# A change to a kernel

A Trainium2 kernel in raw Bass. Each change is traced through the code before it is run; then its result is given, and at the end why.

## The inputs

From the reference program:

~~~python
kernel_name = 'mk_hybrid_d1_jaxref_r8_621e21'
~~~

The reference program's inputs, by name, type and shape:

~~~text
L0_attn_a_q: float32 [4, 1024, 128]
L0_attn_a_w_qs: float32 [128, 1024]
L0_attn_a_w_ks: float32 [128, 1024]
L0_attn_a_w_vs: float32 [128, 1024]
L0_attn_a_w_rel_pos_k: float32 [192, 1024]
L0_attn_a_rel_embed_bias: float32 [1, 8, 1, 128]
L0_attn_a_rel_pos_bias: float32 [1, 8, 1, 128]
L0_attn_a_w_out: float32 [1024, 128]
L0_attn_a_b_out: float32 [128]
L0_attn_b_Wq: float32 [128, 128]
L0_attn_b_bq: float32 [128]
L0_attn_b_Wk: float32 [128, 8]
L0_attn_b_bk: float32 [8]
L0_attn_b_Wv: float32 [128, 8]
L0_attn_b_bv: float32 [8]
L0_attn_b_Wo: float32 [128, 128]
L0_attn_b_bo: float32 [128]
L0_ffn_Wg: float32 [8, 128]
L0_ffn_W1: float32 [8, 512, 128]
L0_ffn_b1: float32 [8, 512]
L0_ffn_Wo: float32 [128, 256]
L0_ffn_bo: float32 [128]
~~~

## The kernel

This version passes the check below. Parts that the changes do not touch are left out, as marked.

~~~python
import math
from contextlib import ExitStack
import numpy as np
import concourse.bass as bass
from concourse import mybir
from concourse.alu_op_type import AluOpType as ALU
F32 = mybir.dt.float32
F32R = mybir.dt.float32r
BF16 = mybir.dt.bfloat16
U32 = mybir.dt.uint32
ACT = mybir.ActivationFunctionType
AX = mybir.AxisListType.X
B, L, D = 4, 1024, 128
NT = B * L // 128
H, DK = 8, 128
NF = 96
E, FH = 8, 256
HB, DB = 16, 8
EPS_LN = 1e-5
EPS_TOPK = 1e-9
RW = 1152
NSP = 9
NP = 12
AHEAD = 9
NEG = -1e30
class Token:
    def __init__(self, sem=None, value=None):
        self.sem, self.value, self.used = sem, value, sem is not None
class Queue:
    def __init__(self, sem):
        self.sem, self.items = sem, []
    def op(self, emit, *waits):
        flat = []
        for w in waits:
            flat += w if isinstance(w, (list, tuple)) else [w]
        flat = [w for w in flat if w is not None]
        for w in flat:
            w.used = True
        t = Token()
        self.items.append((flat, emit, t))
        return t
    def last(self):
        return [i[2] for i in self.items[-1:]]
    def number(self):
        n = 0
        for _, _, t in self.items:
            if t.sem is None and t.used:
                n += 1
                t.sem, t.value = self.sem, n
# ... lines 50 to 64 left out
    def __init__(self, sem):
        self.sem, self.value = sem, 0
    def start(self, queue, out, in_, *waits):
        self.value += 16
        t = Token(self.sem, self.value)
        queue.op(lambda e: e.dma_start(out, in_).then_inc(self.sem, 16), *waits)
        return t
class Bank:
    def __init__(self, n):
        self.n, self.free = n, None
class Program:
    def __init__(self, nc, dram):
        self.nc, self.dr = nc, dram
        self.ctx = ExitStack()
    def sem(self, name):
        return self.ctx.enter_context(self.nc.semaphore(name))
    def fence(self):
        t = []
        for q in (self.pe, self.act, self.dve, self.pool):
            t += q.last()
        return t + self.dma_tokens
    def dma(self, out, in_, *waits, sem=None):
        if sem is None:
            sem = DmaSem(self.sem(f"dma{self.ndma}"))
            self.ndma += 1
        t = sem.start(self.sp, out, in_, *waits)
        return t
    def build(self):
        nc = self.nc
        with self.ctx:
# ... lines 95 to 98 left out
            self.ps = keep.enter_context(nc.psum_tensor("ps", [128, 8, 512], F32))
            self.x = keep.enter_context(nc.sbuf_tensor("x", [128, NT, 128], F32))
            self.ident = keep.enter_context(nc.sbuf_tensor("ident", [128, 128], F32))
            self.maskq = keep.enter_context(nc.sbuf_tensor("maskq", [128, 512], F32))
            self.iota = keep.enter_context(nc.sbuf_tensor("iota", [128, E], F32))
            self.lowmask = keep.enter_context(nc.sbuf_tensor("lowmask", [128, 2], F32))
            sbp = lambda n, s, d: keep.enter_context(nc.sbuf_tensor("p_" + n, s, d))
            self.xh, self.xl = sbp("xh", [128, B * L], F32R), sbp("xl", [128, B * L], F32R)
            self.xn = sbp("xn", [128, 4, 128], F32)
            self.st, self.mv = sbp("st", [128, 8, 6], F32), sbp("mv", [128, 8, 2], F32)
            self.ve, self.sd, self.rs = (sbp(n, [128, 8], F32) for n in ("ve", "sd", "rs"))
            self.wgh, self.wgl = sbp("wgh", [128, E], F32R), sbp("wgl", [128, E], F32R)
            self.wgs, self.wgr = sbp("wgs", [128, E], F32), sbp("wgr", [128, E], F32)
            self.lg, self.ex, self.v8, self.oht = (sbp(n, [128, 8, E], F32) for n in ("lg", "ex", "v8", "oht"))
            self.i8 = sbp("i8", [128, 8, 8], U32)
            self.if8, self.pv2 = sbp("if8", [128, 8, 2], F32), sbp("pv2", [128, 8, 2], F32)
            self.sm, self.den = sbp("sm", [128, 8], F32), sbp("den", [128, 8], F32)
# ... lines 116 to 143 left out
    def constants(self):
        p = self.pool
        cond = dict(pattern=[[-1, 128]], channel_multiplier=1, base=0)
        a = p.op(lambda e: e.memset(self.ident[:, :], 0.0))
        c = p.op(lambda e: e.memset(self.maskq[:, :], 0.0))
        self.t_ident = p.op(lambda e: e.affine_select(out=self.ident[:, :], in_=self.ident[:, :],
                            compare_op=ALU.not_equal, fill=1.0, **cond), a)
        self.t_mask = p.op(lambda e: e.affine_select(out=self.maskq[:, 384:512], in_=self.maskq[:, 384:512],
                           compare_op=ALU.is_ge, fill=NEG, **cond), c)
        self.t_low = self.dma(self.lowmask[:, :], self.dr["low"])
        self.t_const = p.op(lambda e: e.iota(self.iota[:, :], pattern=[[1, E]], base=0, channel_multiplier=0,
                                             allow_small_or_imprecise_dtypes=True))
    def last_row(self, out, name, *waits, cs=slice(0, E)):
        v = self.dr[name][:, cs]
        return [self.dma(out[0:127, :], bass.AP(v.tensor, v.offset, [[0, 127], [1, cs.stop - cs.start]]), *waits),
                self.dma(out[127:128, :], v[1:2, :], *waits)]
    def split(self, hi, lo, src, *waits, eng=None):
        a = self.act.op(lambda e: e.activation(hi, src, ACT.Copy), *waits)
        b = self.dve.op(lambda e: e.tensor_tensor(lo, src, hi.bitcast(F32), ALU.subtract), a)
        return [a, b]
    def mm3(self, e, out, lh, ll, rh, rl):
        e.matmul(out, lh, rh, start=True, stop=False)
        e.matmul(out, lh, rl, start=False, stop=False)
        return e.matmul(out, ll, rh, start=False, stop=True)
    def norm(self, b, X, ready, one=False):
        x, DV = self.x, self.dve
        h = {}
        def stats():
            for n in range(8):
                t = DV.op(lambda e, n=n: e.bn_stats(self.st[:, n, :], x[:, 8 * b + n, :]), ready() if n == 0 else None)
            for n in range(8):
                t = DV.op(lambda e, n=n: e.bn_aggr(self.mv[:, n, :], self.st[:, n, :]), t)
            t = DV.op(lambda e: e.tensor_scalar(self.ve[:, :], self.mv[:, :, 1], EPS_LN, None, ALU.add), t)
            h["s"] = self.act.op(lambda e: e.activation(self.sd[:, :], self.ve[:, :], ACT.Sqrt), t)
        def scale(half):
            if half == 0:
                h["r"] = DV.op(lambda e: e.reciprocal(self.rs[:, :], self.sd[:, :]), h["s"])
            for k in range(4):
                n = 4 * half + k
                h["x"] = DV.op(lambda e, k=k, n=n: e.tensor_scalar(self.xn[:, k, :], x[:, 8 * b + n, :], self.mv[:, n, 0:1],
                               self.rs[:, n:n + 1], ALU.subtract, ALU.mult), h["r"], self.n_end)
            if one:
                h["x"] = DV.op(lambda e: e.memset(self.xn[:, :, 127:128], 1.0), h["x"])
        def turn(half):
            def emit(e):
                for k in range(4):
                    i = e.transpose(self.ps[:, X.n, 128 * k:128 * k + 128], self.xn[:, k, :], self.ident[:, :])
                return i
            self.n_end = self.pe.op(emit, h["x"], X.free, self.t_ident)
            cs = slice(L * b + 512 * half, L * b + 512 * half + 512)
            r = self.split(self.xh[:, cs], self.xl[:, cs], self.ps[:, X.n, :], self.n_end)
            X.free = r[1]
            if half == 0:
                self.t_xn[b] = [None, None]
            self.t_xn[b][half] = r
        return [(stats, ()), (scale, (0,)), (turn, (0,)), (scale, (1,)), (turn, (1,))]
    def gate(self, b, X):
        DV = self.dve
        h = {}
        lb = self.ps[:, X.n, 0:8 * E].rearrange("p (n e) -> p n e", e=E)
        def bc(v, n):
            y = v[:, :]
            return bass.AP(y.tensor, y.offset, [y.ap[0], [1, 8], [0, n]])
        def logits():
            def emit(e):
                for n in range(8):
                    cs = slice(L * b + 128 * n, L * b + 128 * n + 128)
                    i = self.mm3(e, lb[:, n, :], self.xh[:, cs], self.xl[:, cs], self.wgh[:, :], self.wgl[:, :])
                return i
            p = self.pe.op(emit, self.t_wg, *self.t_xn[b], X.free)
            h["l"] = X.free = DV.op(lambda e: e.tensor_copy(self.lg[:, :, :], lb), p)
        def best():
            for n in range(8):
                t = DV.op(lambda e, n=n: e.max(self.v8[:, n, :], self.lg[:, n, :]), h["l"])
            for n in range(8):
                t = DV.op(lambda e, n=n: e.max_index(self.i8[:, n, :], self.v8[:, n, :], self.lg[:, n, :]), t)
            v = self.v8[:, 0, :]
            top = bass.AP(v.tensor, v.offset, [v.ap[0], [8, 8], [0, E]])
            top2 = bass.AP(v.tensor, v.offset, [v.ap[0], [8, 8], [0, 2]])
            a = DV.op(lambda e: e.tensor_tensor(self.ex[:, :, :], self.lg[:, :, :], top, ALU.subtract), t)
            c = DV.op(lambda e: e.tensor_tensor(self.pv2[:, :, :], self.v8[:, :, 0:2], top2, ALU.subtract))
            h["u"] = DV.op(lambda e: e.tensor_copy(self.if8[:, :, :], self.i8[:, :, 0:2]))
            self.act.op(lambda e: e.activation(self.ex[:, :, :], self.ex[:, :, :], ACT.Exp), a)
            h["e"] = self.act.op(lambda e: e.activation(self.pv2[:, :, :], self.pv2[:, :, :], ACT.Exp), c)
        def share():
            pv, sm, den = self.pv2, self.sm, self.den
            t = DV.op(lambda e: e.reduce_sum(sm[:, :], self.ex[:, :, :], axis=AX), h["e"])
            t = DV.op(lambda e: e.reciprocal(sm[:, :], sm[:, :]), t)
            t = DV.op(lambda e: e.tensor_tensor(pv[:, :, :], pv[:, :, :], bc(sm, 2), ALU.mult), t)
            t = DV.op(lambda e: e.tensor_tensor(den[:, :], pv[:, :, 0], pv[:, :, 1], ALU.add), t)
            t = DV.op(lambda e: e.tensor_scalar(den[:, :], den[:, :], EPS_TOPK, None, ALU.add), t)
            t = DV.op(lambda e: e.reciprocal(den[:, :], den[:, :]), t)
            h["t"] = DV.op(lambda e: e.tensor_tensor(pv[:, :, :], pv[:, :, :], bc(den, 2), ALU.mult), t)
        def combine():
            io = self.iota[:, :]
            iob = bass.AP(io.tensor, io.offset, [io.ap[0], [0, 8], [1, E]])
            cb = self.comb[:, 8 * b:8 * b + 8, :]
            for k, dst in ((0, cb), (1, self.oht[:, :, :])):
                ik, vk = self.if8[:, :, k], self.pv2[:, :, k]
                ib = bass.AP(ik.tensor, ik.offset, [ik.ap[0], [2, 8], [0, E]])
                vb = bass.AP(vk.tensor, vk.offset, [vk.ap[0], [2, 8], [0, E]])
                w = DV.op(lambda e, ib=ib, dst=dst: e.tensor_tensor(dst, iob, ib, ALU.is_equal), h["u"], self.t_const)
                t = DV.op(lambda e, vb=vb, dst=dst: e.tensor_tensor(dst, dst, vb, ALU.mult), w, h["t"])
            t = DV.op(lambda e: e.tensor_tensor(cb, cb, self.oht[:, :, :], ALU.add), t)
            self.t_comb[b] = DV.op(lambda e: e.reduce_sum(self.csum[:, 8 * b:8 * b + 8], cb, axis=AX), t)
        return [(logits, ()), (best, ()), (share, ()), (combine, ())]
    def attention_a(self):
        nc, ps, x, dr = self.nc, self.ps, self.x, self.dr
        PE, AC, DV = self.pe, self.act, self.dve
        c = ExitStack()
        with c:
            sb = lambda n, s, d: c.enter_context(nc.sbuf_tensor("a_" + n, s, d))
            xh, xl = self.xh, self.xl
            fh, fl = sb("fh", [NF, 2048], F32R), sb("fl", [NF, 2048], F32R)
            zh, zl = sb("zh", [NF, 2], F32R), sb("zl", [NF, 2], F32R)
            rh, rl = sb("rh", [128, 2048], F32R), sb("rl", [128, 2048], F32R)
            Kh, Kl = sb("Kh", [128, 2, L], F32R), sb("Kl", [128, 2, L], F32R)
            Vh, Vl = sb("Vh", [128, 2, L], F32R), sb("Vl", [128, 2, L], F32R)
            Qh, Ql = sb("Qh", [128, 2, 2, 512], F32R), sb("Ql", [128, 2, 2, 512], F32R)
            Ph, Pl = sb("Ph", [128, 3, 512], F32R), sb("Pl", [128, 3, 512], F32R)
            osb = sb("osb", [128, 512], F32)
            vth, vtl = sb("vth", [128, 128], F32R), sb("vtl", [128, 128], F32R)
            rt = sb("rt", [128, 2, RW], F32)
            sp = sb("sp", [128, NSP, L], F32)
            wst = sb("wst", [128, 4, 128], F32)
            wh, wl = sb("wh", [128, 2, 4, 128], F32R), sb("wl", [128, 2, 4, 128], F32R)
            gst = sb("gst", [NF, 2, 128], F32)
# ... lines 271 to 277 left out
            scr = nc.dram_tensor("scr", (4, 128, RW), F32, kind="Internal").ap()
            X = Bank(7)
# ... lines 280 to 282 left out
            def bout(b):
                y = bo[:, :]
                t_xb[b] = DV.op(lambda e: e.tensor_tensor(x[:, 8 * b:8 * b + 8, :], x[:, 8 * b:8 * b + 8, :],
                                bass.AP(y.tensor, y.offset, [y.ap[0], [0, 8], [1, 128]]), ALU.add), t_bo)
# ... lines 287 to 294 left out
            SC = float(DK) ** -0.5
            NTI = H * NT
            t_wt, t_wv, t_vt, t_out = {}, {}, [None], {}
            st_free = [[]]
            def weights(h):
                s = h % 2
                free = st_free[0] + [t_out.get(4 * 2 * h - 9)]
                hs = slice(128 * h, 128 * h + 128)
                for k, nme in enumerate(("w_qs", "w_ks", "w_vs")):
                    tw = s_w.start(self.sp, wst[:, k, :], dr[nme][:, hs], *free)
# ... lines 305 to 315 left out
            def valueweights(h, part):
                s, out = h % 2, ps[:, 7, 0:128]
                if part == 0:
                    p = PE.op(lambda e: e.transpose(out, wst[:, 2, :], self.ident[:, :]), t_wv[h], X.free, self.t_ident)
                    st_free[0] = st_free[0] + [p]
                    t_vt[0] = self.split(vth[:, :], vtl[:, :], out, p)
                    X.free = t_vt[0][1]
                else:
                    p = PE.op(lambda e: self.mm3(e, out, vth[:, :], vtl[:, :], wh[:, s, 3, :], wl[:, s, 3, :]),
                              t_vt[0], t_wt[h], X.free)
                    t_wv[h] = self.split(wh[:, s, 2, :], wl[:, s, 2, :], out, p)
                    X.free = t_wv[h][1]
            XB = ps[:, 7, :]
            OB = ps[:, 6, :]
# ... lines 330 to 334 left out
            def relunit(h, u):
                s, cs = h % 2, slice(256 * u, 256 * u + 256)
                g = 0 if u < 4 else 1
                out = ps[:, 7, 0:256]
                def emit(e):
                    i = self.mm3(e, out, gh[:, s, g, :], gl[:, s, g, :], fh[:, cs], fl[:, cs])
                    if u == 3:
                        i = self.mm3(e, ps[:, 7, 256:258], gh[:, s, 2, :], gl[:, s, 2, :], zh[:, :], zl[:, :])
                    return i
                p = PE.op(emit, X.free, t_wt[h], t_fs)
                last = pe_R.get(max(pe_R)) if pe_R else None
                if u == 3:
                    fix = DV.op(lambda e: e.tensor_copy(rv[:, 6:7], ps[:, 7, 257:258]), p)
# ... lines 348 to 350 left out
            def qunit(qd):
                h, s = qd // 8, qd % 2
                cols = slice(512 * (qd % 8), 512 * (qd % 8) + 512)
                p = PE.op(lambda e: self.mm3(e, XB, wh[:, h % 2, 0, :], wl[:, h % 2, 0, :], xh[:, cols], xl[:, cols]),
                          X.free, t_wt[h], self.t_xn[(qd % 8) // 2][qd % 2])
                war = [pe_S.get(4 * qd - 5), pe_R.get(4 * qd - 5)]
                a = [AC.op(lambda e, k=k: e.activation(Qh[:, s, k, :], XB, ACT.Identity, bias=bias[:, k, h:h + 1]),
                           p, war, t_bias) for k in range(2)]
                d = [DV.op(lambda e, k=k: e.scalar_tensor_tensor(Ql[:, s, k, :], XB, bias[:, k, h:h + 1],
                           Qh[:, s, k, :].bitcast(F32), ALU.add, ALU.subtract), a) for k in range(2)]
                t_q[qd] = a + d
                X.free = d[1]
            def kunit(bh, half):
                h, b, s = bh // B, bh % B, bh % 2
                cols = slice(L * b + 512 * half, L * b + 512 * half + 512)
                p = PE.op(lambda e: self.mm3(e, XB, wh[:, h % 2, 1, :], wl[:, h % 2, 1, :], xh[:, cols], xl[:, cols]),
                          X.free, t_wt[h], self.t_xn[b][half])
                o = slice(512 * half, 512 * half + 512)
                r = self.split(Kh[:, s, o], Kl[:, s, o], XB, p, pe_S.get(8 * (bh - 1) - 1))
                t_k.setdefault(bh, []).extend(r)
                X.free = r[1]
            def vunit(bh, half):
                h, b, s = bh // B, bh % B, bh % 2
                def emit(e):
                    for j in range(4):
                        cs = slice(L * b + 512 * half + 128 * j, L * b + 512 * half + 128 * j + 128)
                        i = self.mm3(e, ps[:, 7, 128 * j:128 * j + 128], xh[:, cs], xl[:, cs],
                                     wh[:, h % 2, 2, :], wl[:, h % 2, 2, :])
                    return i
# ... lines 380 to 384 left out
            def rchunk(t, k):
                I, qd, s = t % 8, t // 4, (t // 4) % 2
                qs = slice(128 * (t % 4), 128 * (t % 4) + 128)
                rb = (3 * t + k) % 2
                cs = slice(896 - 128 * I + 384 * k, 896 - 128 * I + 384 * k + 384)
                units = [t_rel[u] for u in range(cs.start // 256, (cs.stop - 1) // 256 + 1)]
                pe_R[t] = PE.op(lambda e: self.mm3(e, ps[:, rb, 0:384], Qh[:, s, 1, qs], Ql[:, s, 1, qs],
                                rh[:, cs], rl[:, cs]), rbank_free[rb], t_q[qd], *units)
                rev.setdefault(t, []).append((pe_R[t], rt[:, t % 2, 384 * k:384 * k + 384], ps[:, rb, 0:384],
                                              [t_wd.get(t - 2)], rb))
            def revac(t, k):
                p, dst, src, war, rb = rev[t][k]
                if k == 1:
                    a = DV.op(lambda e: e.tensor_copy(dst, src), p, war)
                else:
                    a = AC.op(lambda e: e.activation(dst, src, ACT.Copy), p, war)
                rbank_free[rb] = a
                rev[t][k] = a
            def rwrite(t):
                t_wd[t] = s_wr[t % 4].start(self.sp, scr[t % 4, :, :], rt[:, t % 2, :], rev[t], t_rd.get(t - 4))
            def rread(t):
                src = bass.AP(scr.tensor, (t % 4) * 128 * RW + 127, [[RW - 1, 128], [1, L]])
                t_rd[t] = s_rd[t % NSP].start(self.sp, sp[:, t % NSP, :], src, t_wd[t], pe_T.get(((t - NSP) // 4, 7)), t_fs)
            def stile(t):
                bh, qd = t // 8, t // 4
                s, q2 = bh % 2, qd % 2
                qs = slice(128 * (t % 4), 128 * (t % 4) + 128)
                def emit(e):
                    for k in range(2):
                        cs = slice(512 * k, 512 * k + 512)
                        i = self.mm3(e, ps[:, 2 + k, :], Qh[:, q2, 0, qs], Ql[:, q2, 0, qs], Kh[:, s, cs], Kl[:, s, cs])
                    return i
                pe_S[t] = PE.op(emit, s_free[0], t_q[qd], t_k[bh])
                w = sp[:, t % NSP, :]
                t_add[t] = DV.op(lambda e: e.tensor_tensor_reduce(
                    out=w, in0=ps[:, 2:4, :].rearrange("p a n -> p (a n)"), in1=w, scale=-1.0, scalar=3e38,
                    op0=ALU.add, op1=ALU.min, accum_out=nm[:, t % 8:t % 8 + 1]), pe_S[t], t_rd[t], t_exp.get(t - 8))
                s_free[0] = t_add[t]
            def softmax(t):
                w = sp[:, t % NSP, :]
                t_exp[t] = AC.op(lambda e: e.activation(w, w, ACT.Exp, bias=nm[:, t % 8:t % 8 + 1], scale=-1.0,
                                 accum_out=ls[:, t % 16:t % 16 + 1]), t_add[t], t_out.get(t // 4 - 4))
            def tblock(qd, j):
                bank, slot = 4 + j % 2, (8 * qd + j) % 3
                def emit(e):
                    for k in range(4):
                        i = e.transpose(ps[:, bank, 128 * k:128 * k + 128],
                                        sp[:, (4 * qd + k) % NSP, 128 * j:128 * j + 128], self.ident[:, :])
                    return i
                p = PE.op(emit, *[t_exp[4 * qd + k] for k in range(4)], tb_free[j % 2])
                pe_T[qd, j] = p
                a = AC.op(lambda e: e.activation(Ph[:, slot, :], ps[:, bank, :], ACT.Copy), p,
                          pe_PV.get((qd, j - 3) if j > 2 else (qd - 1, j + 5)))
                t_PT[qd, j] = a
            def tlow(qd, j):
                bank, slot = 4 + j % 2, (8 * qd + j) % 3
                a = t_PT[qd, j]
                d = DV.op(lambda e: e.tensor_tensor(Pl[:, slot, :], ps[:, bank, :], Ph[:, slot, :].bitcast(F32),
                          ALU.subtract), a)
                tb_free[j % 2] = d
                t_PT[qd, j] = [a, d]
            def pv(qd, j):
                bh = qd // 2
                s, slot = bh % 2, (8 * qd + j) % 3
                cs = slice(128 * j, 128 * j + 128)
                def emit(e):
                    e.matmul(OB, Vh[:, s, cs], Ph[:, slot, :], start=j == 0, stop=False)
                    e.matmul(OB, Vh[:, s, cs], Pl[:, slot, :], start=False, stop=False)
                    return e.matmul(OB, Vl[:, s, cs], Ph[:, slot, :], start=False, stop=j == 7)
                pe_PV[qd, j] = PE.op(emit, t_PT[qd, j], t_v[bh, j // 4], o_free[0] if j == 0 else None)
                if j == 7:
                    o_free[0] = t_lo[qd] = AC.op(lambda e: e.activation(osb[:, :], OB, ACT.Copy), pe_PV[qd, 7], pe_OUT.get(qd - 1))
            def output(qd):
                def emit(e):
                    for k in range(4):
                        i = e.transpose(ps[:, 7, 128 * k:128 * k + 128], osb[:, 128 * k:128 * k + 128], self.ident[:, :])
                    return i
                pe_OUT[qd] = PE.op(emit, t_lo[qd], X.free)
                c4 = (4 * qd) % 16
                r = DV.op(lambda e: e.reciprocal(rv[:, 0:4], ls[:, c4:c4 + 4]), t_exp[4 * qd + 3], t_out.get(qd - 1))
                for k in range(4):
                    n = 4 * (qd % 8) + k
# ... lines 467 to 479 left out
            qunit(0)
            for half in range(2):
                kunit(0, half)
                vunit(0, half)
            for t in range(3):
                for k in range(3):
                    rchunk(t, k)
                    revac(t, k)
                rwrite(t)
                if t:
                    rread(t - 1)
            REL = {-1: (7,), 1: (6,), 3: (5,), 4: (4, 3), 6: (2,), 8: (1,), 10: (0,)}
            rel_at = {}
            for h in range(1, H):
                for ds, us in REL.items():
                    rel_at.setdefault(8 * (4 * h - 1) + ds, []).extend((h, u) for u in us)
            NQ = NTI // 4
            extra = {}
            for b in range(1, B):
                todo = self.norm(b, X, lambda b=b: self.t_x[b]) + [(bout, (b,))]
                for i, it in enumerate(todo):
                    extra.setdefault(i // 3 if b == 1 else 8 * b - 13 + i, []).append(it)
            for b in range(B - 1):
                todo = self.norm(b, X, lambda b=b: t_out[8 * (H - 1) + 2 * b + 1], True) + self.gate(b, X)
                for i, it in enumerate(todo):
                    extra.setdefault(4 * (8 * (H - 1) + 2 * b + 3) + 1 + i, []).append(it)
            for s in range(NTI + 6):
                kq, qd, bh, p = s % 4, s // 4, s // 8, s // 4 - 1
                live, ahead, tlive = s < NTI, s + 3 < NTI, 0 <= p < NQ
                ja, jb = 2 * kq, 2 * kq + 1
                if live and s % 32 == 8 and s // 32 + 1 < H:
                    weights(s // 32 + 1)
                if live and s % 32 in (10, 12) and s // 32 + 1 < H:
                    valueweights(s // 32 + 1, s % 32 // 2 - 5)
                if live:
                    stile(s)
                if tlive:
                    tblock(p, ja)
                if kq == 0 and 0 < p <= NQ:
                    pv(p - 1, 7)
                if ahead:
                    rchunk(s + 3, 0)
                    revac(s + 3, 0)
                if live:
                    softmax(s)
                if tlive:
                    tlow(p, ja)
# ... lines 527 to 550 left out
                if tlive:
                    tlow(p, jb)
                    pv(p, ja)
                for h, u in rel_at.get(s, ()):
                    relunit(h, u)
                for f, a in extra.get(s, ()):
                    f(*a)
            self.t_res = [t_out[8 * (H - 1) + 2 * b + 1] for b in range(B)]
            self.dma_tokens = list(t_wd.values())[-4:] + list(t_rd.values())[-4:]
    def ffn(self, last):
        nc, ps, x, dr = self.nc, self.ps, self.x, self.dr
        PE, AC, DV = self.pe, self.act, self.dve
        f0 = self.fence()
        PO = self.pool
        tag = "g_" if last else "f_"
        xh, xl, comb, csum = self.xh, self.xl, self.comb, self.csum
        c = ExitStack()
        with c:
            sb = lambda n, s, d: c.enter_context(nc.sbuf_tensor(tag + n, s, d))
# ... lines 570 to 580 left out
            tw = [[self.dma(wst[:, k, :], w1[:, k, :], f0)] +
                  self.last_row(wr[:, k, :], "w1r", f0, cs=slice(512 * k, 512 * k + 512)) for k in range(E)]
            to = self.dma(ost[:, :, :], dr["wo_f"].rearrange("(k p) d -> p k d", p=128), f0)
            tb = self.dma(bo[:, :], bass.AP(dr["bo_f"].tensor, 0, [[0, 128], [1, 128]]), f0)
            t_w = []
            for k in range(E):
                d = DV.op(lambda e, k=k: e.tensor_tensor(wst[:, k, :], wst[:, k, :], wr[:, k, :], ALU.subtract), tw[k])
                t_w.append(self.split(Wh[:, k, :], Wl[:, k, :], wst[:, k, :], d, f0))
            t_o = self.split(oh[:, :, :], ol[:, :, :], ost[:, :, :], to)
            hb_free, sig_free, acc_t = [f0] * 4, [None] * 4, {}
            gt_t, tr_free, th_free = [None] * 4, [f0, f0], [None, None]
            acc2_t, merged = {}, {}
            Y, X = Bank(6), Bank(7)
            Y.free = X.free = f0
            def merge(n):
                s = n % 2
                merged[n] = acc_t[n] = DV.op(lambda e: e.tensor_tensor(acc[:, s, :], acc[:, s, :], acc2[:, s, :], ALU.add),
                                             acc_t[n], acc2_t[n])
            def finish(n):
                s = n % 2
                bank = 4 + s
                def tr(e):
                    for k in range(2):
                        i = e.transpose(ps[:, bank, 128 * k:128 * k + 128], acc[:, s, 128 * k:128 * k + 128], self.ident[:, :])
                    return i
                p = PE.op(tr, acc_t[n], tr_free[s])
                r = self.split(th[:, s, :], tl[:, s, :], ps[:, bank, 0:256], p, th_free[s])
                tr_free[s] = r[1]
                acc_t[n] = p
                return s, r
            def project(n, s, r):
                yb = ps[:, 6, 0:128]
                def emit(e):
                    for k in range(2):
                        cs = slice(128 * k, 128 * k + 128)
                        e.matmul(yb, th[:, s, cs], oh[:, k, :], start=k == 0, stop=False)
                        e.matmul(yb, th[:, s, cs], ol[:, k, :], start=False, stop=False)
                        i = e.matmul(yb, tl[:, s, cs], oh[:, k, :], start=False, stop=k == 1)
                    return i
# ... lines 620 to 631 left out
            for i, (n, k) in enumerate(units):
# ... lines 633 to 638 left out
                def emit(e, hb=hb, cs=cs, k=k):
                    e.matmul(hb, xh[:, cs], Wh[:, k, :], start=True, stop=False)
                    e.matmul(hb, xh[:, cs], Wl[:, k, :], start=False, stop=False)
                    return e.matmul(hb, xl[:, cs], Wh[:, k, :], start=False, stop=True)
                p = PE.op(emit, hb_free[i % 4], t_w[k], t_in[b][(n % 8) // 4])
                a = AC.op(lambda e, i=i, hb=hb: e.activation(sig[:, i % 4, :], hb[:, FH:512], ACT.Sigmoid), p, sig_free[i % 4])
                s, first = n % 2, k < 2
                dst = (acc, acc2)[k][:, s, :] if first else gt[:, i % 4, :]
                d = DV.op(lambda e, i=i, hb=hb, n=n, k=k, dst=dst: e.scalar_tensor_tensor(
                    dst, hb[:, 0:FH], comb[:, n, k:k + 1], sig[:, i % 4, :], ALU.mult, ALU.mult),
                    a, self.t_comb[b], (acc_t.get(n - 2), merged.get(n - 2))[k] if first else gt_t[i % 4])
                hb_free[i % 4] = sig_free[i % 4] = d
                if first:
                    (acc_t, acc2_t)[k][n] = d
                elif k in (2, 4):
                    acc_t[n] = gt_t[i % 4] = DV.op(lambda e, i=i, s=s: e.tensor_tensor(
                        acc[:, s, :], acc[:, s, :], gt[:, i % 4, :], ALU.add), d, acc_t[n])
                else:
                    acc2_t[n] = gt_t[i % 4] = PO.op(lambda e, i=i, s=s: e.tensor_tensor(
                        acc2[:, s, :], acc2[:, s, :], gt[:, i % 4, :], ALU.add), d, acc2_t[n])
# ... lines 659 to 675 left out
    def attention_b(self):
        nc, ps, x, dr = self.nc, self.ps, self.x, self.dr
        PE, AC, DV = self.pe, self.act, self.dve
        f0 = self.fence()
        c = ExitStack()
        with c:
            sb = lambda n, s, d: c.enter_context(nc.sbuf_tensor("b_" + n, s, d))
# ... lines 683 to 689 left out
            Q = sb("Q", [128, 2, 4, L], F32R)
            y = sb("y", [128, 2, 512], F32)
            yh = sb("yh", [128, 2, 512], F32R)
            yk = sb("yk", [128, 2, 512], F32R)
            K = sb("K", [128, 2, 4, L], F32R)
            V = sb("V", [128, 2, 8, 32], F32)
# ... lines 696 to 699 left out
            NM = sb("NM", [128, 8, 4, 32], F32)
            P = sb("P", [128, NP, 512], F32)
            os_ = sb("os", [128, 2, 512], F32)
            rl = sb("rl", [128, 2, 4, 4], F32)
            ao = sb("ao", [128, 2, 8, 128], F32)
# ... lines 705 to 714 left out
            t_bq = DV.op(lambda e: e.tensor_scalar(bq[:, 0:4], bq[:, 0:4], RS8, None, ALU.mult), tb)
            t_k0 = self.pool.op(lambda e: e.memset(K[:, :, :, :].bitcast(F32), 0.0), f0)
            t_m0 = DV.op(lambda e: e.memset(mx[:, :, :, :, :], NEG * 10), f0)
            pre = [t_w, t_v, t_bq, tb2, t_nm0, t_v0, t_m0]
            pre = [t for p in pre for t in (p if isinstance(p, list) else [p])]
            t_xb = {}
            def bout(b):
                v = bvo[:, 8:136]
                t_xb[b] = DV.op(lambda e: e.tensor_tensor(x[:, 8 * b:8 * b + 8, :], x[:, 8 * b:8 * b + 8, :],
                                bass.AP(v.tensor, v.offset, [v.ap[0], [0, 8], [1, 128]]), ALU.add), tb2, self.t_res[b])
            XB = ps[:, 7, :]
            X = Bank(7)
            X.free = f0
            st = dict(o=f0)
            mfree, sfree, pfree = [f0] * 3, [f0] * 3, [None] * NP
            yfree, osfree, ahfree = [None, None], [None, None], [None, None]
            nmx = [0]
            nst = [0]
            npr = [0]
            nyy = [0]
            last_S, last_PV, last_AO = {}, {}, {}
            t_qk, t_q2, t_V, t_K = {}, {}, {}, {}
            hold = {"nm": None, "pv": None, ("mx", 0): None, ("mx", 1): None}
            def proj(b, g, half):
                cs = slice(L * b + 512 * half, L * b + 512 * half + 512)
                os = slice(512 * half, 512 * half + 512)
                p = PE.op(lambda e: self.mm3(e, XB, wh[:, g, :], wl[:, g, :], xh[:, cs], xl[:, cs]),
                          X.free, pre, self.t_xn[b][half])
                k = nyy[0] % 2
                nyy[0] += 1
                d = AC.op(lambda e: e.activation(y[:, k, :], XB, ACT.Identity, bias=bq[:, g:g + 1],
                          scale=RS8 if g < 4 else 1.0), p, yfree[k])
                X.free = d
                a = AC.op(lambda e: e.activation(yh[:, k, :], y[:, k, :], ACT.Copy), d)
                m = 0 if g < 4 else 1
                dst = Q[:, b % 2, g, os] if g < 4 else yk[:, half, :]
                yfree[k] = DV.op(lambda e: e.scalar_tensor_tensor(dst, yh[:, k, :].bitcast(F32), self.lowmask[:, m:m + 1],
                                 y[:, k, :], ALU.mult, ALU.add), a, last_S.get(b - 2) if g < 4 else t_K.get((b - 1, half)),
                                 self.t_low)
                t = [yfree[k]]
                if g == 4:
                    t = [AC.op(lambda e, q=q: e.activation(K[32 * q:32 * q + 32, b % 2, q, os],
                         yk[32 * q:32 * q + 32, half, :].bitcast(F32), ACT.Copy), yfree[k], last_S.get(b - 2), t_k0) for q in range(4)]
                    t_K[b, half] = t[-1]
                t_qk.setdefault((b, g), []).extend(t[-1:])
            def values(b):
                def emit(e):
                    for j in range(8):
                        cs = slice(L * b + 128 * j, L * b + 128 * j + 128)
                        i = self.mm3(e, ps[:, 7, 8 * j:8 * j + 8], xh[:, cs], xl[:, cs], vh[:, :], vl[:, :])
                    return i
                p = PE.op(emit, X.free, *self.t_xn[b])
                bv = bvo[:, 0:8]
                t_V[b] = DV.op(lambda e: e.tensor_tensor(V[:, b % 2, :, 0:8], ps[:, 7, 0:64].rearrange("p (j d) -> p j d", d=8),
                               bass.AP(bv.tensor, bv.offset, [bv.ap[0], [0, 8], [1, 8]]), ALU.add), p, pre, last_PV.get(b - 2))
                X.free = t_V[b]
            def maximum(b, g, I, q, part):
                k = nmx[0] % 3
                nmx[0] += 1
                w = min(512, 128 * (I + 1) - 512 * part)
                diag = I // 4 == part
                def emit(e):
                    return e.matmul(ps[:, k, 0:w], Q[:, b % 2, g, 128 * I:128 * I + 128],
                                    K[:, b % 2, q, 512 * part:512 * part + w], start=True, stop=True)
                p = PE.op(emit, mfree[k], t_qk[b, g], t_qk[b, 4])
                to = mx[:, g % 2, I, q, part:part + 1]
                if diag:
                    mfree[k] = DV.op(lambda e: e.tensor_tensor_reduce(
                        out=junk[:, k, 0:w], in0=ps[:, k, 0:w], in1=self.maskq[:, 512 - w:512], scale=1.0, scalar=-3e38,
                        op0=ALU.add, op1=ALU.max, accum_out=to), p, hold["mx", g % 2], t_m0, self.t_mask)
                else:
                    mfree[k] = DV.op(lambda e: e.reduce_max(to, ps[:, k, 0:w], axis=AX), p, hold["mx", g % 2], t_m0)
            def shift(b, g):
                t = DV.op(lambda e: e.tensor_tensor(m4[:, :, :], mx[:, g % 2, :, :, 0], mx[:, g % 2, :, :, 1], ALU.max), *mfree)
                hold["mx", g % 2] = t
                th = DV.op(lambda e: e.tensor_scalar(m4h[:, :, :], m4[:, :, :], -1.0, None, ALU.mult), t)
                t1 = DV.op(lambda e: e.tensor_copy(NM[:, :, :, 24], m4h[:, :, :].bitcast(F32)), th, hold["nm"], t_nm0)
                t2 = DV.op(lambda e: e.scalar_tensor_tensor(NM[:, :, :, 25], m4[:, :, :], -1.0, m4h[:, :, :].bitcast(F32),
                           ALU.mult, ALU.subtract), th)
                hold["t"] = [t1, t2]
            def shift2(b, g, half):
                def tr(e):
                    for k in range(4):
                        i = e.transpose(ps[:, 7, 128 * k:128 * k + 128],
                                        NM[:, 4 * half + k, :, :].rearrange("p q r -> p (q r)"), self.ident[:, :])
                    return i
                hold["nm"] = PE.op(tr, hold["t"], X.free)
                os = slice(512 * half, 512 * half + 512)
                X.free = DV.op(lambda e: e.tensor_tensor(Q[:, b % 2, g, os], XB, Q[:, b % 2, g, os].bitcast(F32), ALU.add),
                                hold["nm"])
                t_q2.setdefault((b, g), []).append(X.free)
            def scores(b, g, ch, J, q):
                off = max(0, 128 * (J - 4 * ch))
# ... lines 808 to 811 left out
                def emit(e):
                    return e.matmul(ps[:, k, off:512], K[:, b % 2, q, 128 * J:128 * J + 128],
                                    Q[:, b % 2, g, 512 * ch + off:512 * ch + 512], start=True, stop=True)
                p = PE.op(emit, sfree[k - 3], t_q2[b, g][ch])
                last_S[b] = p
                sfree[k - 3] = AC.op(lambda e: e.activation(P[:, pt, off:512], ps[:, k, off:512], ACT.Exp), p, pfree[pt])
                t = sfree[k - 3]
                if diag:
                    t = self.pool.op(lambda e: e.affine_select(out=P[:, pt, off:off + 128], in_=P[:, pt, off:off + 128],
                                     compare_op=ALU.is_ge, fill=0.0, pattern=[[1, 128]], channel_multiplier=-1, base=0), t)
                return pt, t
            def weighted(b, g, ch, J, pts):
                off = max(0, 128 * (J - 4 * ch))
                def emit(e):
                    for q in range(4):
                        i = e.matmul(ps[32 * q:32 * q + 32, 6, off:512], V[:, b % 2, J, :], P[:, pts[q][0], off:512],
                                     start=J == 4 * ch + 3, stop=J == 0, skip_group_check=True)
                    return i
                p = PE.op(emit, [t for _, t in pts], t_V[b], st["o"] if J == 4 * ch + 3 else None)
                for pt, _ in pts:
                    pfree[pt] = p
                hold["pv"] = last_PV[b] = p
            def normal1(b, g, ch):
                a = AC.op(lambda e: e.activation(os_[:, ch, :], ps[:, 6, :], ACT.Copy), hold["pv"], osfree[ch])
                st["o"] = a
                hold["os", b, g, ch] = a
            def normal2(b, g, ch):
                def tr(e):
                    for t in range(4):
                        i = e.transpose(ps[:, 7, 128 * t:128 * t + 128], os_[:, ch, 128 * t:128 * t + 128], self.ident[:, :])
                    return i
                osfree[ch] = PE.op(tr, hold["os", b, g, ch], X.free)
                v = ps[:, 7, :].rearrange("p (t q r) -> p t q r", t=4, q=4)
                d = DV.op(lambda e: e.reciprocal(rl[:, ch, :, :], v[:, :, :, 8]), osfree[ch])
                rk = rl[:, ch, :, :]
                rb = bass.AP(rk.tensor, rk.offset, [rk.ap[0], [4, 4], [1, 4], [0, 8]])
                dst = ao[:, b % 2, 4 * ch:4 * ch + 4, 32 * g:32 * g + 32].rearrange("p t (q d) -> p t q d", q=4)
                X.free = DV.op(lambda e: e.tensor_tensor(dst, v[:, :, :, 0:8], rb, ALU.mult), d, last_AO.get(b - 2))
                hold["ao", b] = X.free
            def out1(b, half):
                def tr(e):
                    for k in range(4):
                        i = e.transpose(ps[:, 7, 128 * k:128 * k + 128], ao[:, b % 2, 4 * half + k, :], self.ident[:, :])
                    return i
                p = PE.op(tr, X.free, hold["ao", b])
                last_AO[b] = p
                hold["oh", half] = self.split(ah[:, half, :], al[:, half, :], XB, p, ahfree[half])
                X.free = hold["oh", half][1]
            def out2(b, half):
                def emit(e):
                    for k in range(4):
                        cs = slice(128 * k, 128 * k + 128)
                        i = self.mm3(e, ps[:, 7, cs], ah[:, half, cs], al[:, half, cs], wh[:, 5, :], wl[:, 5, :])
                    return i
                p = PE.op(emit, hold["oh", half], X.free)
                ahfree[half] = p
                n0 = 8 * b + 4 * half
                X.free = DV.op(lambda e: e.tensor_tensor(x[:, n0:n0 + 4, :], XB.rearrange("p (k d) -> p k d", k=4),
                                x[:, n0:n0 + 4, :], ALU.add), p, t_xb[b])
                t_end[b] = X.free
            def spread(many, few, start=0):
                r, at = list(many[:start]), 0
                rest = many[start:]
                for i, m in enumerate(rest):
                    r.append(m)
                    upto = len(few) * (i + 1) // len(rest)
                    r += few[at:upto]
                    at = upto
                return r
            def first(b):
                return [(proj, (b, k, half)) for k in (4, 0) for half in range(2)] + [(values, (b,))]
            def prepare(n):
                if n > 15:
                    return []
                b, g = n // 4, n % 4
                m = [(maximum, (b, g, I, q, part)) for I in range(7, -1, -1) for q in range(4) for part in range(1 + I // 4)]
                p = [(proj, (b, g + 1, half)) for half in range(2)] if g < 3 else first(b + 1) if b + 1 < B else []
                return spread(m[:32], p) + m[32:]
            def chain(n):
                b, g = n // 4, n % 4
                m = prepare(n + 1)[:AHEAD]
                k = AHEAD // 3
                return m[:k] + [(shift, (b, g))] + m[k:2 * k] + [(shift2, (b, g, 0))] + m[2 * k:] + [(shift2, (b, g, 1))]
            def cost(f, a):
                if f is maximum:
                    return 65 + min(512, 128 * (a[2] + 1) - 512 * a[4])
                return {proj: 660, shift: 600, shift2: 660, weighted: 0}.get(f, 500)
            def finish(n):
                b, g = n // 4, n % 4
                r, prev, pts = [], [], {}
                price, pw = [], 0
                def sc(ch, J, q):
                    pts.setdefault((ch, J), []).append(scores(b, g, ch, J, q))
                for ch in range(2):
                    for J in range(4 * ch + 3, -1, -1):
                        w = 512 - max(0, 128 * (J - 4 * ch))
                        r += [(sc, (ch, J, q)) for q in range(3)] + prev + [(sc, (ch, J, 3))]
                        price += [0.5 * w + 54] * 3 + [1.67 * pw] * len(prev) + [0.5 * w + 54]
                        pw = w
                        prev = [(lambda ch, J: weighted(b, g, ch, J, pts[ch, J]), (ch, J))]
                        if J == 0:
                            prev.append((normal1, (b, g, ch)))
                return r, prev, price
            for f, a in first(0) + prepare(0) + chain(0):
                f(*a)
            late, tail = self.norm(B - 1, X, lambda: self.t_res[B - 1]) + [(bout, (b,)) for b in range(B)], []
            t_end = [None] * B
            for n in range(16):
# ... lines 920 to 926 left out
                price.insert(k, 0)
                side = prepare(n + 1)[AHEAD:] + chain(n + 1) if n < 15 else []
                side = spread(side, late, 9) if side else late
                late = [(normal2, (b, g, 1))]
                if g == 3:
                    late += [(o, (b, half)) for half in range(2) for o in (out1, out2)]
                if g == 0 and b:
                    late += self.norm(b - 1, X, lambda b=b: t_end[b - 1], True) + self.gate(b - 1, X)
                total, ahead, done, spent = sum(price), sum(cost(f, a) for f, a in side), 0, 0
                for i, (f, a) in enumerate(main):
                    f(*a)
                    done += price[i]
                    while i >= 4 and side and spent * total < ahead * done:
                        h, c2 = side.pop(0)
                        h(*c2)
# ... lines 942 to 947 left out
def build(nc, dram):
    p = Program(nc, dram)
    p.build()
def log_gamma(x):
    f = np.float32
    co = [676.520368121885098567009190444019, -1259.13921672240287047156078755283, 771.3234287776530788486528258894,
          -176.61502916214059906584551354, 12.507343278686904814458936853, -0.13857109526572011689554707,
          9.984369578019570859563e-6, 1.50563273514931155834e-7]
    z = (x - f(1)).astype(f)
    s = np.full_like(x, f(0.99999999999980993227684700473478))
    for i, c in enumerate(co):
        s = (s + f(c) / (z + f(i + 1))).astype(f)
    t = (f(7.5) + z).astype(f)
    lt = (f(math.log(7.5)) + np.log1p((z / f(7.5)).astype(f))).astype(f)
    return (((z + f(.5) - t / lt) * lt).astype(f) + (f(math.log(math.sqrt(2 * math.pi))) + np.log(s)).astype(f)).astype(f)
# ... lines 963 to 977 left out
def kernel(**inputs):
# ... lines 979 to 986 left out
    def rows(w):
        a = np.zeros(w.shape[:-1] + (32,), w.dtype)
        for k in range(3):
            a[..., 8 * k:8 * k + 8] = w
        return a
# ... lines 992 to 1017 left out
    dram = {k: nc.dram_tensor(f"in_{k}", v.shape, mybir.dt.from_np(v.dtype), kind="ExternalInput").ap()
            for k, v in arrays.items()}
    dram["out"] = nc.dram_tensor("out_0", (B * L, D), F32, kind="ExternalOutput").ap()
# ... lines 1021 to 1024 left out
~~~

## The check

Each version is built for the chip and then run in the instruction-level simulator with its race detector on. The run must end, and the outputs must be finite and agree with the reference within bounds. A version can fail by a data race, a semaphore race, a deadlock, NaN or inf, wrong values, a read of memory that it has not written, or a refusal by the build. The simulator fills memory that was never written with NaN and refuses most reads of bytes that still belong to an earlier tile.

## Change 1, to the kernel above

~~~diff
--- before.py
+++ after.py
@@ -171,8 +171,10 @@
         def stats():
             for n in range(8):
                 t = DV.op(lambda e, n=n: e.bn_stats(self.st[:, n, :], x[:, 8 * b + n, :]), ready() if n == 0 else None)
+            h["b"] = t
+        def total():
             for n in range(8):
-                t = DV.op(lambda e, n=n: e.bn_aggr(self.mv[:, n, :], self.st[:, n, :]), t)
+                t = DV.op(lambda e, n=n: e.bn_aggr(self.mv[:, n, :], self.st[:, n, :]), h["b"])
             t = DV.op(lambda e: e.tensor_scalar(self.ve[:, :], self.mv[:, :, 1], EPS_LN, None, ALU.add), t)
             h["s"] = self.act.op(lambda e: e.activation(self.sd[:, :], self.ve[:, :], ACT.Sqrt), t)
         def scale(half):
@@ -196,7 +198,7 @@
             if half == 0:
                 self.t_xn[b] = [None, None]
             self.t_xn[b][half] = r
-        return [(stats, ()), (scale, (0,)), (turn, (0,)), (scale, (1,)), (turn, (1,))]
+        return [(stats, ()), (total, ()), (scale, (0,)), (turn, (0,)), (scale, (1,)), (turn, (1,))]
     def gate(self, b, X):
         DV = self.dve
         h = {}
@@ -215,8 +217,10 @@
         def best():
             for n in range(8):
                 t = DV.op(lambda e, n=n: e.max(self.v8[:, n, :], self.lg[:, n, :]), h["l"])
+            h["m"] = t
+        def place():
             for n in range(8):
-                t = DV.op(lambda e, n=n: e.max_index(self.i8[:, n, :], self.v8[:, n, :], self.lg[:, n, :]), t)
+                t = DV.op(lambda e, n=n: e.max_index(self.i8[:, n, :], self.v8[:, n, :], self.lg[:, n, :]), h["m"])
             v = self.v8[:, 0, :]
             top = bass.AP(v.tensor, v.offset, [v.ap[0], [8, 8], [0, E]])
             top2 = bass.AP(v.tensor, v.offset, [v.ap[0], [8, 8], [0, 2]])
@@ -246,7 +250,7 @@
                 t = DV.op(lambda e, vb=vb, dst=dst: e.tensor_tensor(dst, dst, vb, ALU.mult), w, h["t"])
             t = DV.op(lambda e: e.tensor_tensor(cb, cb, self.oht[:, :, :], ALU.add), t)
             self.t_comb[b] = DV.op(lambda e: e.reduce_sum(self.csum[:, 8 * b:8 * b + 8], cb, axis=AX), t)
-        return [(logits, ()), (best, ()), (share, ()), (combine, ())]
+        return [(logits, ()), (best, ()), (place, ()), (share, ()), (combine, ())]
     def attention_a(self):
         nc, ps, x, dr = self.nc, self.ps, self.x, self.dr
         PE, AC, DV = self.pe, self.act, self.dve
@@ -498,11 +502,11 @@
             for b in range(1, B):
                 todo = self.norm(b, X, lambda b=b: self.t_x[b]) + [(bout, (b,))]
                 for i, it in enumerate(todo):
-                    extra.setdefault(i // 3 if b == 1 else 8 * b - 13 + i, []).append(it)
+                    extra.setdefault(i // 4 if b == 1 else 8 * b - 14 + i, []).append(it)
             for b in range(B - 1):
                 todo = self.norm(b, X, lambda b=b: t_out[8 * (H - 1) + 2 * b + 1], True) + self.gate(b, X)
                 for i, it in enumerate(todo):
-                    extra.setdefault(4 * (8 * (H - 1) + 2 * b + 3) + 1 + i, []).append(it)
+                    extra.setdefault(4 * (8 * (H - 1) + 2 * b + 3) + 1 + 3 * i // 4, []).append(it)
             for s in range(NTI + 6):
                 kq, qd, bh, p = s % 4, s // 4, s // 8, s // 4 - 1
                 live, ahead, tlive = s < NTI, s + 3 < NTI, 0 <= p < NQ
@@ -745,18 +749,25 @@
                 d = AC.op(lambda e: e.activation(y[:, k, :], XB, ACT.Identity, bias=bq[:, g:g + 1],
                           scale=RS8 if g < 4 else 1.0), p, yfree[k])
                 X.free = d
-                a = AC.op(lambda e: e.activation(yh[:, k, :], y[:, k, :], ACT.Copy), d)
+                hold["y", b, g, half] = k, AC.op(lambda e: e.activation(yh[:, k, :], y[:, k, :], ACT.Copy), d)
+            def proj2(b, g, half):
+                os = slice(512 * half, 512 * half + 512)
                 m = 0 if g < 4 else 1
+                k, a = hold["y", b, g, half]
                 dst = Q[:, b % 2, g, os] if g < 4 else yk[:, half, :]
                 yfree[k] = DV.op(lambda e: e.scalar_tensor_tensor(dst, yh[:, k, :].bitcast(F32), self.lowmask[:, m:m + 1],
                                  y[:, k, :], ALU.mult, ALU.add), a, last_S.get(b - 2) if g < 4 else t_K.get((b - 1, half)),
                                  self.t_low)
-                t = [yfree[k]]
-                if g == 4:
-                    t = [AC.op(lambda e, q=q: e.activation(K[32 * q:32 * q + 32, b % 2, q, os],
-                         yk[32 * q:32 * q + 32, half, :].bitcast(F32), ACT.Copy), yfree[k], last_S.get(b - 2), t_k0) for q in range(4)]
-                    t_K[b, half] = t[-1]
-                t_qk.setdefault((b, g), []).extend(t[-1:])
+                hold["yk", half] = yfree[k]
+                if g < 4:
+                    t_qk.setdefault((b, g), []).append(yfree[k])
+            def spreadkeys(b, half):
+                os = slice(512 * half, 512 * half + 512)
+                for q in range(4):
+                    t = AC.op(lambda e, q=q: e.activation(K[32 * q:32 * q + 32, b % 2, q, os],
+                              yk[32 * q:32 * q + 32, half, :].bitcast(F32), ACT.Copy), hold["yk", half], last_S.get(b - 2), t_k0)
+                t_K[b, half] = t
+                t_qk.setdefault((b, 4), []).append(t)
             def values(b):
                 def emit(e):
                     for j in range(8):
@@ -879,13 +890,15 @@
                     at = upto
                 return r
             def first(b):
-                return [(proj, (b, k, half)) for k in (4, 0) for half in range(2)] + [(values, (b,))]
+                return [(proj, (b, 4, 0)), (proj, (b, 4, 1)), (proj2, (b, 4, 0)), (proj2, (b, 4, 1)), (proj, (b, 0, 0)),
+                        (spreadkeys, (b, 0)), (proj, (b, 0, 1)), (proj2, (b, 0, 0)), (spreadkeys, (b, 1)), (proj2, (b, 0, 1)),
+                        (values, (b,))]
             def prepare(n):
                 if n > 15:
                     return []
                 b, g = n // 4, n % 4
                 m = [(maximum, (b, g, I, q, part)) for I in range(7, -1, -1) for q in range(4) for part in range(1 + I // 4)]
-                p = [(proj, (b, g + 1, half)) for half in range(2)] if g < 3 else first(b + 1) if b + 1 < B else []
+                p = [(o, (b, g + 1, half)) for o in (proj, proj2) for half in range(2)] if g < 3 else first(b + 1) if b + 1 < B else []
                 return spread(m[:32], p) + m[32:]
             def chain(n):
                 b, g = n // 4, n % 4
@@ -895,7 +908,7 @@
             def cost(f, a):
                 if f is maximum:
                     return 65 + min(512, 128 * (a[2] + 1) - 512 * a[4])
-                return {proj: 660, shift: 600, shift2: 660, weighted: 0}.get(f, 500)
+                return {proj: 300, proj2: 660, spreadkeys: 300, shift: 600, shift2: 660}.get(f, 500)
             def finish(n):
                 b, g = n // 4, n % 4
                 r, prev, pts = [], [], {}
~~~

### Trace

1. Hunks in order.
 - `norm`: `stats` is cut in two. `total` holds `bn_aggr` (`st` to `mv`), the `ve` add and the Sqrt into `sd`. All eight aggregates wait on `h["b"]` instead of on each other. The list grows from 5 to 6 items.
 - `gate`: `best` is cut, and `place` holds `max_index`, `ex`, `pv2`, `if8` and the Exps. The list grows from 4 to 5.
 - `attention_a`: the `extra` step numbers change.
 - `attention_b`: `proj` is cut into `proj`, `proj2` and `spreadkeys`. Buffers are `y`, `yh`, `yk`, `Q`, `K`; bank 7; dictionary keys `hold["y",...]` and `hold["yk",half]`.
 - `first`, `prepare` and `cost` are adapted.

2. Aggregates. Does the `ve` add still see all of `mv`? It waits on `t`, the eighth `bn_aggr`. The Trainium skill says the VectorE queue is strict FIFO, so the eighth counted completion stands behind seven earlier ones. The eight `bn_stats` are already collected through their last token in the same form. Each aggregate waits on the eighth `bn_stats`, which covers `st[:, n, :]`. The read-after-write is held by a semaphore, as that skill demands for one engine. `h["b"]` is set in `stats`, which precedes `total` in the list.

3. `place`. `max_index` waits on `h["m"]`, the eighth `max`. Instruction `a` waits on the eighth `max_index`, and `c` and the `if8` copy follow it on the VectorE queue, so `v8` and `i8` are complete for them. `h["e"]` and `h["u"]` are set in `place`, before `share` and `combine` read them. Sound.

4. Can other work fall between `stats` and `total` and overwrite `st`, or between `best` and `place` and overwrite `lg` or `v8`? Only another norm or gate writes these, so their step ranges matter.
 - b=1: seven items, `i // 4` gives steps 0,0,0,0,1,1,1.
 - b=2: `8*2-14+i` gives 2 to 8. b=3 gives 10 to 16.
 No range overlaps. `turn(0)` for b=2 is i=3, step 5; before it was i=2 with base 3, also 5. `turn(1)` is step 7 in both, and `bout` is step 8 in both. For b=1, `turn(0)` (i=3) stays in step 0 and `turn(1)` (i=5) in step 1. Hence `self.t_xn[b]` exists for `kunit` and `qunit` at the same steps as before.

5. The late normalisations in `attention_a`. The base is `4*(56+2b+3)+1`: 237, 245, 253. With eleven items, `3*i//4` for i=0..10 is 0,0,1,2,3,3,4,5,6,6,7. Ranges: 237-244, 245-252, 253-260. The loop ends at s=261, since NTI+6=262, so nothing is dropped. The old range for b=2 ended at 261. `ready()` looks up `t_out[57+2b]` at the unchanged base step. `output` is called in lines left out, but the lookup's step does not move.

6. `turn(1)` now comes at base+3 instead of base+4. Could it overwrite `xh` columns still read? Batch b's last head has queries 56+2b and 57+2b, whose tiles end at 231+8b, below 237+8b+3. The split waits on `n_end`, a TensorE transpose behind all earlier matmuls, and matmuls complete in program order by the Trainium skill's TensorE page. Closed.

7. Across norms: `ve` is rewritten by the next `total` on VectorE after a `reciprocal` that waited on the Sqrt. `sd` is rewritten by a Sqrt that waits on a later VectorE token than that reciprocal. `xn` is guarded by `self.n_end`. Good.

8. `y` and `yh` slots. `proj` reads `yfree[k]` when it is issued, but `proj2` sets it. Can two `proj` with one k be issued with no `proj2` between? In `first`: proj(4,0) k=0, proj(4,1) k=1, proj2(4,0), proj2(4,1), proj(0,0) k=0, spreadkeys 0, proj(0,1) k=1, proj2(0,0), spreadkeys 1, proj2(0,1). Each slot is released before reuse. In `prepare` with g<3 the order is proj 0, proj 1, proj2 0, proj2 1. Four calls toggle `nyy` twice, and `first` toggles four times, so k equals the half every time.

9. Does the cut `[:AHEAD]` break that order? With four items over 32 maxima, an item lands after maximum 8, 16, 24, 32, so the first nine entries are eight maxima and proj 0. With `first` (eleven items), `11*(i+1)//32` reaches 1 at 3 and 2 at 6: m,m,m,p0,m,m,m,p1,m. The remainder is `prepare(n + 1)[AHEAD:]`, run before the next `chain`. No other `proj` comes between, and `spread` keeps the order of `side`.

10. `hold["yk", half] = yfree[k]` is written for g<4 also. Could `spreadkeys` pick up the wrong token? spreadkeys(b,0) is issued before proj2(0,0), and spreadkeys(b,1) before proj2(0,1), so both read the g=4 token. A later VectorE token would cover the earlier write anyway.

11. `yk` reuse: `proj2` for g=4 waits on `t_K.get((b - 1, half))`, the last of the four ScalarE copies of the former batch. `K` waits on `last_S.get(b - 2)` and `t_k0`. `Q[:, b % 2, g, os]` waits on `last_S.get(b - 2)`. The earliest item for batch b+1 is issued in `chain` during g=1 of batch b, when all scores of b-1 are emitted, so the token is final. For maxima of b-1, the scores token comes later on TensorE.

12. Readers of `t_qk`: `maximum(b,g,...)` needs both halves of g and of 4. All preparation items lie within the first 32 maxima of the previous group, and `prepare(n+1)` starts after. At the start, `first(0)` issues all eleven items before `prepare(0)`. `scores` stands behind these maxima on TensorE. `values` is still last in `first`, before `weighted`.

13. Bank 7: `proj` sets `X.free = d`, the ScalarE read, and neither new function touches PSUM. Closures capture locals of their own call, and `q=q` is bound. Operand partitions and dtypes are those of the removed lines.

14. Every wait names a token already emitted, so queue order is a topological order and no cycle arises. `cost` loses `weighted`, which never enters `side`; the new names are defined before `cost` runs.

15. `late`: for n=0 it has ten items, norm(3) before the `bout`s. From n=4b it has twelve, run at 4b+1. `out2` of b-1 runs at 4b, so `t_end[b-1]` is set before `stats` asks. t_xn[3] is ready long before batch 3 is projected during n=9. The final norm there is norm(2), at n=13.

16. Some lines in `ffn` and `attention_a` that consume the longer lists of `norm` and `gate` are left out.

17. Weighing: no fault found. The riskiest new access is the ScalarE write of `y[:, k, :]` in `proj`, now apart from its reader. It is closed by `p, yfree[k]` with the orders in `first` and `prepare`. What remains is the hidden consumers of the lists. The forecast is that the version passes.

Verdict before the run: it passes the check (chance of passing: 88 in 100).

### Result

The version passed the check.

## Why change 1 passed

A near version read memory that it had not written, or went out of bounds:

~~~text
RuntimeError: Attempt to read data for sbuf tensor p_comb (id: 32) accessed memory that's uninitialized
~~~

From that version to this one:

~~~diff
--- before.py
+++ after.py
@@ -507,5 +507,5 @@
                 todo = self.norm(b, X, lambda b=b: t_out[8 * (H - 1) + 2 * b + 1], True) + self.gate(b, X)
                 for i, it in enumerate(todo):
-                    extra.setdefault(4 * (8 * (H - 1) + 2 * b + 3) + 1 + i, []).append(it)
+                    extra.setdefault(4 * (8 * (H - 1) + 2 * b + 3) + 1 + 3 * i // 4, []).append(it)
             for s in range(NTI + 6):
                 kq, qd, bh, p = s % 4, s // 4, s // 8, s // 4 - 1
~~~

The longer lists could most easily have broken the late scheduling in `attention_a`. There `self.norm(b, X, ..., True) + self.gate(b, X)` now has 6 + 5 = 11 items, and items run only through `extra.get(s, ())` with `s` in `range(NTI + 6)`, so `s` ends at 261.

The line that keeps it right is `extra.setdefault(4 * (8 * (H - 1) + 2 * b + 3) + 1 + 3 * i // 4, [])`. For b=2 it places the items at steps 253 to 260.

The near version had `+ 1 + i`: for b=2, steps 253 to 263. Items 9 and 10, `share` and `combine`, were keyed to 262 and 263 and never ran, without any error there. `combine` is what writes `self.comb[:, 8 * b:8 * b + 8, :]`, so tiles 16 to 23 stayed unwritten. This matches the message that `p_comb` was read uninitialized; the likely reader is the `comb[:, n, k:k + 1]` operand in `ffn`, since the message names no instruction.

With `+ i` the ranges also overlapped (237 to 247 with 245 to 255). The new form gives 237 to 244, 245 to 252 and 253 to 260.

The deciding rule comes from the code: a key past the last `s` is silently dropped.

The trace in hindsight. Step 5 decided it: eleven items, ends at 244, 252 and 260, the loop's last step 261, "so nothing is dropped". Recounted, these hold, as do the ranges in step 4, the tile bound 231+8b in step 6, the interleavings in steps 8 and 9, and the ten and twelve items in step 15. The final weighing named the `y` slots as the riskiest access; the near run shows the dropped `combine` was the sharper risk, and step 5 had closed it. Step 16 rests on left-out lines, and step 5 partly on the unseen `output`. The pass settles the doubt about hidden consumers of the longer lists in this run of the checker, and settles nothing about the chip.

To carry over. When a change lengthens a list of work items keyed to loop steps, compute the last key for every batch against the loop's last step, and check that successive ranges sharing buffers stay apart; items past the end vanish silently.
